# A change to a kernel

A Trainium2 kernel in raw Bass. Each change is traced through the code before it is run; then its result is given, and at the end why.

## The inputs

The reference program's inputs, by name, type and shape:

~~~text
x: float32 [16, 128, 1024]
ctx_4096: float32 [16, 128, 1024]
mask_SxS2_bk0: bool [128, 128]
L0_xattn_w_q: float32 [1024, 1024]
L0_xattn_w_k: float32 [256, 1024]
L0_xattn_w_v: float32 [256, 1024]
L0_xattn_w_out: float32 [1024, 1024]
L0_ffn_w12: float32 [2048, 1024]
L0_ffn_b12: float32 [2048]
L0_ffn_w3: float32 [1024, 1024]
L0_ffn_b3: float32 [1024]
~~~

## The kernel

This version passes the check below. Parts that the changes do not touch are left out, as marked.

~~~python
from contextlib import ExitStack
import concourse.bass as bass
from concourse import mybir
F32 = mybir.dt.float32
F16 = mybir.dt.float16
BF16 = mybir.dt.bfloat16
U32 = mybir.dt.uint32
U8 = mybir.dt.uint8
ALU = mybir.AluOpType
ACT = mybir.ActivationFunctionType
AX_X = mybir.AxisListType.X
RMAX = bass.bass_isa.ReduceOp.max
P = 128
D = 1024
KC = D // P
SEQ = 128
HEADS, GROUPS, DH = 32, 8, 32
HPG = HEADS // GROUPS
KV = GROUPS * DH
TOK = 16 * SEQ
U = 2
AB = U * SEQ
NB = TOK // AB
FB = 512
NF = TOK // FB
FT = FB // P
M = D
MC = M // P
HALF = 512
EPS = 1e-5
VW = DH + 2
EXPONENT = 0x7F800000
MASKED = -(2.0 ** 100)
XN_SCALE = 2.0 ** 8
W_SCALE = 2.0 ** 13
Q_FACTOR = 2.0 ** -13 * DH ** -0.5
KV_FACTOR = 2.0 ** -20
C_SCORE = 2.0 ** -14
C_OUT = 2.0 ** -19
C_HID = 2.0 ** -21
C_FFN = 2.0 ** -26
NDMA_STACK = 12
def xattn_ffn(nc, x, ctx_t, mask, wq_t, wk_t, wv_t, wo_t, w12_t, b12_t, w3_t, b3_row, out):
    x_blocks = x.rearrange("(b u p) d -> b p u d", b=NB, p=P)
    x1_dram = nc.dram_tensor("x1_scratch", (TOK, D), F32, kind="Internal").ap()
# ... lines 46 to 48 left out
    def at(blocks, i):
        return blocks[bass.ds(i, 1)].rearrange("o p u d -> (o p) u d")
    with ExitStack() as stack:
        def sb(name, shape, dt):
            return stack.enter_context(nc.sbuf_tensor(name, shape, dt))
        def sem(name):
            return stack.enter_context(nc.semaphore(name))
# ... lines 56 to 59 left out
        def carve(arena, at_, n, dt=F16):
            w = n * (2 if dt is F32 else 1)
            v = arena[:, at_:at_ + w]
            return (v.bitcast(dt) if dt is F32 else v), at_ + w
# ... lines 64 to 96 left out
        score = sb("score", [P, 4, U, HPG * SEQ], F32)
# ... lines 98 to 104 left out
        yn = yn.rearrange("p (s c n) -> p s c n", s=2, c=KC)
        hid, o = carve(arena_work, o, 2 * MC * FB)
        hid = hid.rearrange("p (s c n) -> p s c n", s=2, c=MC)
        y_res, o = carve(arena_work, o, FT * D, F32)
        y_res = y_res.rearrange("p (u d) -> p u d", u=FT)
        assert o <= arena_work.shape[1], o
        silu = prob_t[:, :, :, :, :].rearrange("p a b c d -> p (a b c d)")[:, 0:2 * 2 * FB].bitcast(F32) \
            .rearrange("p (r n) -> p r n", r=2)
        gated = score[:, 0, :, :]
        b3_all = score[:, 2, :, :].rearrange("p u n -> p (u n)")
        ident = sb("ident", [P, P], F32)
        mask_u8 = sb("mask_u8", [P, SEQ], U8)
        mask_add = sb("mask_add", [P, SEQ], F32)
        b12 = sb("b12", [P, 2 * MC], F32)
        b2_scaled = sb("b2_scaled", [P, MC], F32)
        NW = 5 + 2 + 4 + MC + 4
        NSCALE = NW - (MC - 1)
        CH_K, CH_V, CH_O = 3, 6, 7
        CH_12, CH_3 = CH_O + 4, CH_O + 4 + MC
        w_max = sb("w_max", [P, NSCALE], F32)
        w_top = sb("w_top", [P, NSCALE], F32)
        w_exp = sb("w_exp", [P, NSCALE], F32)
        w_inv = sb("w_inv", [P, NSCALE], F32)
        w_scale = sb("w_scale", [P, NSCALE], F32)
        ctx_max = sb("ctx_max", [P, 1], F32)
# ... lines 130 to 145 left out
        row_max = sb("row_max", [P, 4, U * HPG], F32)
        neg_max = sb("neg_max", [P, 4, U * HPG], F32)
# ... lines 148 to 156 left out
        bank = [stack.enter_context(nc.psum_tensor(f"bank{i}", [P, HALF], F32)) for i in range(8)]
        B_SCORE, B_TURN, B_AV, B_ATTN_T, B_DENSE = bank[0:2], bank[2:4], bank[4], bank[5], bank[6:8]
        B_FFN = bank[4:8]
        B_XT = bank[0:4]
        s_mask, s_b12, s_b3 = sem("mask_loaded"), sem("b12_loaded"), sem("b3_loaded")
        s_wload = [sem(f"weights_loaded_{i}") for i in range(8)]
        s_wload += [sem(f"weights_loaded_{i}") if i in (11, 14, 15) else None for i in range(8, 16)]
        s_wlook, s_w12max, s_w12init = sem("w12_looked_at"), sem("w12_max_step"), sem("w12_max_init")
        s_wmax, s_wtop, s_wscale = sem("w_max_done"), sem("w_top_done"), sem("w_scale_done")
        s_wrow, s_wone, s_ctxrow, s_ctxone = sem("w_max_turned"), sem("w_one_done"), sem("ctx_turned"), sem("ctx_one_done")
        s_whi, s_wready = sem("w_hi_done"), sem("w_ready")
        s_wscaled, s_wpool = sem("w_scaled_on_pool"), sem("w_ready_on_pool")
        s_ident, s_vinit, s_ones = sem("ident_done"), sem("v_init_done"), sem("ones_done")
        s_xfirst = sem("first_row_tile_loaded")
        s_xload, s_ctxload, s_xres = sem("x_loaded"), sem("ctx_loaded"), sem("x_res_loaded")
        s_ctxmax, s_ctxtop, s_ctxscale = sem("ctx_max_done"), sem("ctx_top_done"), sem("ctx_scale_done")
        s_ctxhi, s_ctx = sem("ctx_hi_done"), sem("ctx_ready")
        s_norm, s_stat, s_var, s_rstd = sem("norm_done"), sem("stats_done"), sem("var_done"), sem("rstd_done")
        s_xt, s_xthi, s_xn = sem("x_turned"), sem("xn_hi_done"), sem("xn_ready")
        s_dense, s_dhi, s_dread = sem("dense_done"), sem("dense_hi_done"), sem("dense_read")
        s_qst = [sem("q_stack_loaded_0"), sem("q_stack_loaded_1")]
        s_kst = sem("k_stack_loaded")
        s_score, s_sread, s_neg, s_prob = sem("score_done"), sem("score_read"), sem("neg_max_done"), sem("prob_done")
        s_pt, s_pthi, s_ptread = sem("prob_turned"), sem("prob_t_hi_done"), sem("prob_t_ready")
        s_av, s_inv, s_avread = sem("av_done"), sem("inv_sum_done"), sem("attn_ready")
# ... lines 182 to 193 left out
        def dense0(t):
            return 0 if isinstance(t, int) and t == 0 else 16 * t - 4
        STEPS = GROUPS + 4
        CTX_SCALE_AT = 2
        ROWS_AT, ROWS_AT_END = GROUPS, 6
        FIRST = (0, 1, 2, 3, 6, 7, 8, 9, 4, 5, 10, 11)
        def ch_q(m):
            return (0, 1, 2, 2, 4, 4, 5, 5)[m]
        def parts(n):
            return 2 if n in (2, 4, 5) else 1
        def parts_before(n):
            return sum(parts(k) for k in range(n))
        def place(t, unit):
            return FIRST[unit] if isinstance(t, int) and t == 0 else unit
        def alone(engine):
            engine.sem_inc(s_alone, 1)
        chunks = []
        def q_pair(m, slot):
            chunks.append((ch_q(m), wq_t[m:m + 2].rearrange("k p n -> p k n"), slot, 2,
                           wq[:, 0, m:m + 2].rearrange("p m c o -> p (m c) o"),
                           wq[:, 1, m:m + 2].rearrange("p m c o -> p (m c) o")))
# ... lines 215 to 237 left out
        def stage(n):
            _, _, slot, width, _, _ = chunks[n]
            if slot >= 8:
                return arena_in[:, 4096 * (slot - 8):4096 * (slot - 7)].bitcast(F32)
            if slot >= 4:
                flat = score[:, :, :, :].rearrange("p m u n -> p (m u n)")
                return flat[:, (slot - 4) * 1024:(slot - 4 + width) * 1024]
            return wstage[:, slot * 1024:(slot + width) * 1024]
        def scale_of(n):
            return n if n <= CH_12 else CH_12 if n < CH_3 else n - (MC - 1)
        def col(n):
            return slice(scale_of(n), scale_of(n) + 1)
        W_OUT_SUM_AT = {0: CH_O, 1: CH_O + 1, 5: CH_O + 2, 6: CH_O + 3}
        W_OUT_TOP_AT = {2: CH_O, 3: CH_O + 1, 6: CH_O + 2, 7: CH_O + 3}
        W_OUT_AT = {3: CH_O, 4: CH_O + 1, 7: CH_O + 2, 8: CH_O + 3}
        TOP_ORDER = (0, 1, "ctx", 2, 3, 4, 5, 6)
        def top_bank(n):
            return (B_AV, B_ATTN_T)[TOP_ORDER.index(n) % 2] if n in TOP_ORDER else B_ATTN_T
# ... lines 256 to 258 left out
        def ready(n, part=None):
            if n in W12_ON_POOL:
                return s_wpool, W12_ON_POOL.index(n) + 1
            whole = sum(parts(k) for k in range(n) if k not in W12_ON_POOL)
            return s_wready, whole + (parts(n) if part is None else part + 1)
        def half_of(n, part):
            _, _, _, width, hi, lo = chunks[n]
            src = stage(n)
            if parts(n) == 1:
                return src.rearrange("p (c o) -> p c o", c=KC), hi, lo
            src = src.rearrange("p (c o) -> p c o", c=2 * KC)[:, KC * part:KC * part + KC]
            return src, hi[:, KC * part:KC * part + KC], lo[:, KC * part:KC * part + KC]
        def split_in(t):
            if isinstance(t, int) and t == 1:
                return W_OUT_AT
            if isinstance(t, int) and t == NB - 1:
                return W12_AT
            if isinstance(t, int) and t == NB:
                return W12_AT_END
            return {}
        def rows_dst(t):
            if isinstance(t, int) and t >= NB:
                return yn[:, :, :, AB * (t - NB):AB * (t - NB) + AB]
            return xn
        @block.sync
        def _(sp):
            def load_chunk(n):
                for last in sorted(set(w_arrival[n][0])):
                    sp.wait_ge(*ready(last))
                if n == CH_12 + 2:
                    sp.wait_ge(s_dense, dense0(NB - 1) + GROUPS)
                if n in (CH_12 + 5, CH_12 + 6):
                    sp.wait_ge(s_dense, dense0(NB - 1) + GROUPS + 4)
                dst = stage(n) if parts(n) == 1 else stage(n).rearrange("p (k n) -> p k n", k=2)
                sp.dma_start(dst, chunks[n][1]).then_inc(s_wload[chunks[n][2]], 16)
            def load_ctx(t):
                sp.wait_ge(s_ctx, 4 * t)
                alone(sp)
                sp.dma_start(ctx_in[:, :], ctx_t[bass.ds(t, 1)].rearrange("o p n -> (o p) n")).then_inc(s_ctxload, 16)
            def stack_q(t, half):
                sp.wait_ge(s_dread, dense0(t) + place(t, 4 * half + 3) + 1)
                for j in range(HPG):
                    for r, part in ((0, 0), (1, 1), (2, 0)):
                        sp.dma_start(q_stack[DH * r:DH * r + DH, 4 * half:4 * half + 4, j, :],
                                     q_part[DH * j:DH * j + DH, half, part]).then_inc(s_qst[half], 16)
            def stack_k(t):
                sp.wait_ge(s_dread, dense0(t) + place(t, GROUPS + 1) + 1)
                for g in range(4):
                    for r, part in ((0, 0), (1, 0), (2, 1)):
                        sp.dma_start(k_stack[DH * r:DH * r + DH, :, g, :],
                                     k_part[DH * g:DH * g + DH, part]).then_inc(s_kst, 16)
            def load_x(t):
                sp.wait_ge(s_xt, 4 * t)
                alone(sp)
                rows = at(x1_blocks, t - NB) if isinstance(t, int) and t >= NB else at(x_blocks, t)
                sp.dma_start(x_in, rows).then_inc(s_xload, 16)
            def store_x1(t):
                sp.wait_ge(s_dread, dense0(t + 1) if not (isinstance(t, int) and t == NB) else dense0(t) + 4)
                alone(sp)
                sp.dma_start(at(x1_blocks, t - 1), x_res).then_inc(s_x1, 16)
                if not (isinstance(t, int) and t == NB):
                    sp.wait_ge(s_x1, 16 * t)
                    alone(sp)
                    sp.dma_start(x_res, at(x_blocks, t)).then_inc(s_xres, 16)
            def iteration(t, early=(), late=(), tail=()):
                load_x(t + 1)
                for n in early:
                    load_chunk(n)
                for half in range(2):
                    sp.wait_ge(s_score, 16 * (t - 1) + 8 * half + 8)
                    alone(sp)
                    stack_q(t, half)
                    if half == 0 and not (isinstance(t, int) and t == NB - 1):
                        load_ctx(t + 1)
                for n in late:
                    load_chunk(n)
                sp.wait_ge(s_score, 16 * t)
                alone(sp)
                stack_k(t)
                for n in tail:
                    load_chunk(n)
# ... lines 340 to 346 left out
            load_x(1)
            sp.dma_start(mask_u8[:, :], mask).then_inc(s_mask, 16)
            stack_q(0, 0)
            load_ctx(1)
# ... lines 351 to 393 left out
            load_chunk(CH_3 + 1)
            sp.wait_ge(s_pt, 16 * NB)
            sp.dma_start(b3_all, b3_row.broadcast_to([P, D])).then_inc(s_b3, 16)
            sp.wait_ge(s_dense, dense0(NB) + 4)
            sp.dma_start(y_res, at(x1_ffn, 0)).then_inc(s_yres, 16)
# ... lines 399 to 403 left out
        def _(pool):
            def top(n):
                pool.wait_ge(s_wmax, scale_of(n) + 1)
                pool.partition_all_reduce(w_top[:, col(n)], w_max[:, col(n)], P, RMAX).then_inc(s_wtop, 1)
            def chunk_lo(n):
                _, _, _, _, hi, lo = chunks[n]
                i = W12_ON_POOL.index(n)
                src = stage(n)
                pool.wait_ge(s_whi, parts_before(n) + 1)
                pool.tensor_tensor(src, src, w_scale[:, col(n)].broadcast_to([P, src.shape[1]]), ALU.mult)\
                    .then_inc(s_wscaled, 1)
                pool.wait_ge(s_wscaled, i + 1)
                pool.tensor_tensor(lo, src.rearrange("p (c o) -> p c o", c=KC), hi, ALU.subtract)\
                    .then_inc(s_wpool, 1)
            def root(n, r):
                pool.wait_ge(s_var, n + 1)
                pool.tensor_tensor(rstd[:, r:r + 1], var_scaled[:, r:r + 1], minus_half[:, :], ALU.pow)\
                    .then_inc(s_rstd, 1)
            def split_ctx(t, k):
# ... lines 423 to 425 left out
                if k == 0:
                    pool.wait_ge(s_ctxscale, t + 1)
                    if not (isinstance(t, int) and t == 0):
                        pool.wait_ge(s_dense, dense0(t))
                pool.tensor_tensor(hi, ctx_in[:, cols], spread, ALU.mult).then_inc(s_ctxhi, 1)
                pool.wait_ge(s_ctxhi, 8 * t + 2 * k + 1)
                pool.tensor_tensor(ctx_in[:, cols], ctx_in[:, cols], spread, ALU.mult).then_inc(s_ctxhi, 1)
                pool.wait_ge(s_ctxhi, 8 * t + 2 * k + 2)
                pool.tensor_tensor(lo, ctx_in[:, cols], hi, ALU.subtract).then_inc(s_ctx, 1)
            def iteration(t, tops=(), los=(), los_after=()):
                if not (isinstance(t, int) and t == NB):
                    for k in range(4):
                        split_ctx(t, k)
                for n in tops:
                    top(n)
                for n in los:
                    chunk_lo(n)
                for u in range(U):
                    root(2 * t + 2 + u, u)
                for n in los_after:
                    chunk_lo(n)
            pool.memset(ident[:, :], 0.0).then_inc(s_ident, 1)
            pool.wait_ge(s_ident, 1)
            pool.affine_select(out=ident[:, :], in_=ident[:, :], compare_op=ALU.not_equal, fill=1.0, base=0,
# ... lines 450 to 470 left out
            def ffn_block(f, prefetch):
                for u in range(FT):
                    if isinstance(f, int) and f == 0:
                        top(CH_3 + u)
                    if prefetch:
                        root(2 * NB + FT * (f + 1) + u, u % 2)
                pool.wait_ge(s_yres, 16 * f + 16)
                for u in range(FT):
                    ins = pool.tensor_tensor(y_res[:, u], y_res[:, u], b3_all, ALU.add)
                ins.then_inc(s_yresb, 1)
            ffn_block(0, True)
            with pool.Fori(1, NF - 1) as f:
# ... lines 483 to 485 left out
        def _(act):
            w12_free = {CH_12: GROUPS, CH_12 + 4: GROUPS + 1, CH_12 + 5: GROUPS + 2, CH_12 + 6: GROUPS + 4}
            def high(n, part=0):
                slot = chunks[n][2]
                src, hi, _ = half_of(n, part)
                act.wait_ge(s_wload[slot], w_arrival[n][1])
                act.wait_ge(s_wscale, scale_of(n) + 1)
                if n in (CH_12 + 3, CH_12 + 6, CH_12 + 7):
                    act.wait_ge(*ready(n - 1))
                if n in w12_free:
                    act.wait_ge(s_dense, dense0(NB - 1) + w12_free[n])
                if n == CH_3:
                    act.wait_ge(s_dense, dense0(NB) + 4)
                act.activation(hi, src, ACT.Copy, scale=w_scale[:, col(n)]).then_inc(s_whi, 1)
            def chunk_sum(n):
                _, _, slot, _, hi, _ = chunks[n]
                act.wait_ge(s_wload[slot], w_arrival[n][1])
                act.activation(hi.bitcast(BF16), stage(n).rearrange("p (c o) -> p c o", c=KC * parts(n)), ACT.Abs,
                               accum_out=w_max[:, col(n)]).then_inc(s_wmax, 1)
            def turned_hi(t):
                for q in range(4):
                    u, h = q // 2, q % 2
                    act.wait_ge(s_xt, 4 * t + q + 1)
                    if q == 0 and isinstance(t, int) and t == NB:
                        for r in range(2):
                            act.wait_ge(s_qst[r], 16 * NDMA_STACK * NB)
                    if q == 0 and not (isinstance(t, int) and t in (0, NB + 1)):
                        act.wait_ge(s_dense, dense0(t - 1) + place(t - 1, GROUPS - 1) + 1)
                    act.activation(rows_dst(t)[:, 0, 4 * h:4 * h + 4, P * u:P * u + P],
                                   B_XT[q][:, :].rearrange("p (c n) -> p c n", c=4), ACT.Copy).then_inc(s_xthi, 1)
            def q_hi(t, m):
                if m % 4 == 0 and not (isinstance(t, int) and t == 0):
                    act.wait_ge(s_qst[m // 4], 16 * NDMA_STACK * t)
                act.wait_ge(s_dense, dense0(t) + place(t, m) + 1)
                act.activation(q_part[:, m // 4, 0, m % 4], B_DENSE[m % 2][:, 0:AB], ACT.Copy,
                               scale=Q_FACTOR).then_inc(s_dhi, 1)
            def k_hi(t, b):
                if b == 0 and not (isinstance(t, int) and t == 0):
                    act.wait_ge(s_kst, 16 * NDMA_STACK * t)
                act.wait_ge(s_dense, dense0(t) + place(t, GROUPS + b) + 1)
                act.activation(k_part[:, 0, b], B_DENSE[b][:, 0:AB], ACT.Copy, scale=KV_FACTOR).then_inc(s_dhi, 1)
            def v_hi(t, u, attend):
                if u == 0 and attend:
                    act.wait_ge(s_av, 8 * t)
                act.wait_ge(s_dense, dense0(t) + place(t, GROUPS + 2 + u) + 1)
                act.activation(v_aug[:, 0, u, :, 0:DH], B_DENSE[u][:, 0:KV].rearrange("p (g w) -> p g w", g=GROUPS),
                               ACT.Copy, scale=KV_FACTOR).then_inc(s_dhi, 1)
            def exps(a, m, u):
                act.wait_ge(s_neg, 8 * a + m + 1)
                for j in range(HPG):
                    s = score[:, m % 4, u, SEQ * j:SEQ * j + SEQ]
                    ins = act.activation(s, s, ACT.Exp, bias=neg_max[:, m % 4, HPG * u + j:HPG * u + j + 1],
                                         scale=c_score[:, m:m + 1])
                ins.then_inc(s_prob, 1)
            def prob_hi(a, m):
                for u in range(U):
                    if u == 0 and m >= 2:
                        act.wait_ge(s_av, 8 * a + m - 1)
                    act.wait_ge(s_pt, 16 * a + 2 * m + u + 1)
                    act.activation(prob_t[:, m % 2, 0, u], B_TURN[u][:, :], ACT.Copy).then_inc(s_pthi, 1)
            def attn_hi(t, m):
                a = t - 1
                act.wait_ge(s_ot, 8 * a + m + 1)
                if m == 0:
                    act.wait_ge(s_dense, dense0(t))
                act.activation(attn_t[:, 0, m], B_ATTN_T[:, 0:AB], ACT.Copy).then_inc(s_othi, 1)
            def iteration(t, project, attend):
                a = t - 1
                split = split_in(t)
                for s in range(STEPS):
                    if attend and 1 <= s <= GROUPS:
                        exps(a, s - 1, 0)
                    if attend and 2 <= s < GROUPS + 2:
                        prob_hi(a, s - 2)
                    if s in split:
                        high(split[s])
                    if attend and 4 <= s:
                        attn_hi(t, s - 4)
                    if project and 1 <= s <= GROUPS:
                        q_hi(t, s - 1)
                    if attend and 1 <= s <= GROUPS:
                        exps(a, s - 1, 1)
                    if project and s in (GROUPS + 1, GROUPS + 2):
                        k_hi(t, s - GROUPS - 1)
                    if isinstance(t, int) and t == 1 and s in W_OUT_SUM_AT:
                        chunk_sum(W_OUT_SUM_AT[s])
                if project:
                    v_hi(t, 0, attend)
                    v_hi(t, 1, attend)
                turned_hi(t + 1)
                if STEPS in split:
                    high(split[STEPS])
            chunk_sum(0)
            chunk_sum(1)
# ... lines 580 to 614 left out
            def y_hi(f):
                for q in range(8):
                    act.wait_ge(s_yt, 8 * (f - 1) + q + 1)
                    if q == 0:
                        act.wait_ge(s_h, 16 * f)
                    act.activation(yn[:, 0, 4 * (q % 2):4 * (q % 2) + 4, P * (q // 2):P * (q // 2) + P],
                                   B_XT[q % 4][:, :].rearrange("p (c n) -> p c n", c=4), ACT.Copy).then_inc(s_ythi, 1)
# ... lines 622 to 642 left out
        def _(pe):
            def turn_top(n):
                pe.wait_ge(s_wmax, n + 1)
                if n in TOP_ORDER:
                    k = TOP_ORDER.index(n)
                    if k >= 2 and TOP_ORDER[k - 2] == "ctx":
                        pe.wait_ge(s_ctxscale, 1)
                    elif k >= 2:
                        pe.wait_ge(s_wscale, TOP_ORDER[k - 2] + 1)
                else:
                    pe.wait_ge(s_wscale, n)
                pe.transpose(top_bank(n)[0:1, 0:P], w_max[:, col(n)], ident[:, :]).then_inc(s_wrow, 1)
            def spread_top(n):
                pe.wait_ge(s_wone, n + 1)
                pe.matmul(top_bank(n)[:, 0:1], ones[:, :], w_one[:, n:n + 1], start=True, stop=True).then_inc(s_wtop, 1)
            def turn_ctx_top(t):
                pe.wait_ge(s_ctxmax, t + 1)
                if isinstance(t, int) and t == 0:
                    pe.wait_ge(s_wscale, 2)
                dst = top_bank("ctx") if isinstance(t, int) and t == 0 else B_AV
                pe.transpose(dst[0:1, 0:P], ctx_max[:, :], ident[:, :]).then_inc(s_ctxrow, 1)
            def spread_ctx_top(t):
                pe.wait_ge(s_ctxone, t + 1)
                dst = top_bank("ctx") if isinstance(t, int) and t == 0 else B_AV
                pe.matmul(dst[:, 0:1], ones[:, :], ctx_one[:, :], start=True, stop=True).then_inc(s_ctxtop, 1)
            def product(dst, lhs, rhs, before=None):
                for c in range(KC):
                    if before:
                        before(c)
                    for n, (a, b) in enumerate(((0, 0), (0, 1), (1, 0))):
                        ins = pe.matmul(dst, lhs(a, c), rhs(b, c), start=(c == 0 and n == 0),
                                        stop=(c == KC - 1 and n == 2))
                return ins
            def dense(t, k, dst, lhs, rhs, before=None):
                if not (isinstance(t, int) and t == 0 and k < 2):
                    pe.wait_ge(s_dread, dense0(t) + k - 1)
                product(dst, lhs, rhs, before).then_inc(s_dense, 1)
            def q_proj(t, m, before=None):
                if isinstance(t, int) and t == 0:
                    pe.wait_ge(*ready(ch_q(m), m % 2 if parts(ch_q(m)) == 2 else None))
                if m == 0:
                    pe.wait_ge(s_xn, 4 * t + 4)
                dense(t, place(t, m), B_DENSE[m % 2][:, 0:AB], lambda s, c: wq[:, s, m, c], lambda s, c: xn[:, s, c],
                      before)
            def k_proj(t, b, before=None):
                if b == 0:
                    pe.wait_ge(s_ctx, 4 * t + 4)
                    if isinstance(t, int) and t == 0:
                        pe.wait_ge(*ready(CH_K))
                dense(t, place(t, GROUPS + b), B_DENSE[b][:, 0:AB], lambda s, c: wk[:, s, c, P * b:P * b + P],
                      lambda s, c: ctx[:, s, c], before)
            def v_proj(t, u):
                if isinstance(t, int) and t == 0:
                    pe.wait_ge(*ready(CH_V))
                dense(t, place(t, GROUPS + 2 + u), B_DENSE[u][:, 0:KV], lambda s, c: ctx[:, s, c, P * u:P * u + P],
                      lambda s, c: wv[:, s, c])
            def scores(t, m):
                a = t - 1
                if m == 0:
                    pe.wait_ge(s_kst, 16 * NDMA_STACK * t)
                    pe.wait_ge(s_xn, 4 * t + 4)
                if m % 4 == 0:
                    pe.wait_ge(s_qst[m // 4], 16 * NDMA_STACK * t)
                for u in range(U):
                    if m >= 1:
                        pe.wait_ge(s_sread, 16 * a + 2 * m + u - 1)
                    for j in range(HPG):
                        ins = pe.matmul(B_SCORE[u][:, SEQ * j:SEQ * j + SEQ],
                                        q_stack[0:3 * DH, m, j, SEQ * u:SEQ * u + SEQ],
                                        k_stack[0:3 * DH, m // 4, m % 4, SEQ * u:SEQ * u + SEQ],
                                        start=True, stop=True)
                    ins.then_inc(s_score, 1)
            def turn_prob(a, m):
                for u in range(U):
                    pe.wait_ge(s_prob, 16 * a + 2 * m + u + 1)
                    if m >= 1:
                        pe.wait_ge(s_ptread, 16 * a + 2 * m + u - 1)
                    for j in range(HPG):
                        ins = pe.transpose(B_TURN[u][:, SEQ * j:SEQ * j + SEQ],
                                           score[:, m % 4, u, SEQ * j:SEQ * j + SEQ], ident[:, :])
                    ins.then_inc(s_pt, 1)
            def weigh(t, m):
                a = t - 1
# ... lines 726 to 730 left out
                for u in range(U):
                    for j in range(HPG):
                        dst = B_AV[:, VW * (HPG * u + j):VW * (HPG * u + j) + VW]
                        for n, (p, v) in enumerate(((0, 0), (0, 1), (1, 0))):
                            ins = pe.matmul(dst, prob_t[:, m % 2, p, u, SEQ * j:SEQ * j + SEQ], v_aug[:, v, u, m],
                                            start=(n == 0), stop=(n == 2))
                ins.then_inc(s_av, 1)
            def turn_attn(a, m, with_top=None):
                pe.wait_ge(s_avread, 8 * a + m + 1)
                if m >= 1:
                    pe.wait_ge(s_otread, 8 * a + m)
                if with_top is not None:
                    pe.wait_ge(s_wscale, with_top + 1)
                for u in range(U):
                    ins = pe.transpose(B_ATTN_T[:, P * u:P * u + P], attn[:, m % 2, P * u:P * u + P], ident[:, :])
                ins.then_inc(s_ot, 1)
            def turn_x(t, attend):
                for q in range(4):
                    u, h = q // 2, q % 2
                    if q == 2 and isinstance(t, int) and t == 0:
                        turn_top(0)
                    if h == 0:
                        pe.wait_ge(s_norm, 2 * t + u + 1)
                    if attend and q == 0:
                        pe.wait_ge(s_sread, 16 * (t - 1))
                    if attend and q == 2:
                        pe.wait_ge(s_ptread, 16 * (t - 1))
                    for c in range(4):
                        ins = pe.transpose(B_XT[q][:, P * c:P * c + P],
                                           x_in[:, u, P * (4 * h + c):P * (4 * h + c) + P], ident[:, :])
                    ins.then_inc(s_xt, 1)
            def out_proj(t, q, k):
                a = t - 1
                h, u = q // 2, q % 2
                if q == 0:
                    pe.wait_ge(s_otread, 8 * a + 8)
                if isinstance(t, int) and t == 1 and u == 0:
                    pe.wait_ge(*ready(CH_O + 2 * h + 1))
                dense(t, k, B_DENSE[q % 2][:, :], lambda s, c: attn_t[:, s, c, P * u:P * u + P],
                      lambda s, c: wo[:, h, s, c])
            def iteration(t, project, attend):
                a = t - 1
                for s in range(STEPS):
                    if not project and s < 4:
                        out_proj(t - 1, s, 12 + s)
                    if attend and s < GROUPS:
                        scores(t, s)
                    if isinstance(t, int) and t == 1 and s in W_OUT_TOP_AT:
                        if s >= 5:
                            pe.wait_ge(s_otread, s - 4)
                        turn_top(W_OUT_TOP_AT[s])
                    if project and s == CTX_SCALE_AT - 1:
                        turn_ctx_top(t)
                    if project and s == CTX_SCALE_AT:
                        spread_ctx_top(t)
                    if attend and 2 <= s < GROUPS + 2:
                        turn_prob(a, s - 2)
                    if attend and 3 <= s < GROUPS + 3:
                        weigh(t, s - 3)
                    if isinstance(t, int) and t == 1 and s in W_OUT_TOP_AT:
                        spread_top(W_OUT_TOP_AT[s])
                    if attend and 4 <= s:
                        turn_attn(a, s - 4, W_OUT_TOP_AT.get(s) if isinstance(t, int) and t == 1 else None)
                    if project:
                        if s < GROUPS:
                            q_proj(t, s)
                        elif s < GROUPS + 2:
                            k_proj(t, s - GROUPS)
                        else:
                            v_proj(t, s - GROUPS - 2)
                turn_x(t + 1, attend)
                if not (isinstance(t, int) and t == NB - 1):
                    for q in range(4):
                        out_proj(t, q, 12 + q if project else q)
# ... lines 805 to 811 left out
            def top_in(n):
                def before(c):
                    if c == 3:
                        turn_top(n)
                    if c == 6:
                        spread_top(n)
                return before
# ... lines 819 to 823 left out
            spread_top(2)
            q_proj(0, 2, top_in(CH_K))
            q_proj(0, 3)
            k_proj(0, 0, top_in(4))
            k_proj(0, 1)
            q_proj(0, 4, top_in(5))
            q_proj(0, 5)
            q_proj(0, 6, top_in(CH_V))
            q_proj(0, 7)
            turn_x(1, False)
            for u in range(U):
                v_proj(0, u)
            iteration(1, True, True)
            with pe.Fori(2, NB - 1) as t:
                iteration(t, True, True)
            iteration(NB - 1, True, True)
            iteration(NB, False, True)
            def turn_y(f, half):
                for q in range(4 * half, 4 * half + 4):
                    u, h = q // 2, q % 2
                    if h == 0:
                        pe.wait_ge(s_norm, 2 * NB + FT * f + u + 1)
                    if q >= 4:
                        pe.wait_ge(s_yn, 8 * (f - 1) + q - 3)
                    for c in range(4):
                        ins = pe.transpose(B_XT[q % 4][:, P * c:P * c + P],
                                           y_in[:, u, P * (4 * h + c):P * (4 * h + c) + P], ident[:, :])
                    ins.then_inc(s_yt, 1)
            def ffn_block(f, prefetch):
                start = isinstance(f, int) and f == 0
# ... lines 854 to 883 left out
                    def last_hidden(c):
                        if q == 0 and c == KC - 1:
                            pe.wait_ge(s_hid, 8 * f + MC)
# ... lines 887 to 895 left out
        def _(dve):
            links = [0]
            def link(ins):
                ins.then_inc(s_chain, 1)
                links[0] += 1
                dve.wait_ge(s_chain, links[0])
            def chunk_max(n):
                slot = chunks[n][2]
                dve.wait_ge(s_wload[slot], w_arrival[n][1])
                dve.tensor_reduce(w_max[:, col(n)], stage(n), AX_X, ALU.max, apply_absolute_value=True)\
                   .then_inc(s_wmax, 1)
            def chunk_scale(n):
                c = col(n)
                if n < CH_12:
                    dve.wait_ge(s_wrow, n + 1)
                    dve.tensor_reduce(w_one[:, n:n + 1], top_bank(n)[0:1, 0:P], AX_X, ALU.max).then_inc(s_wone, 1)
                dve.wait_ge(s_wtop, scale_of(n) + 1)
                link(dve.tensor_scalar(w_top[:, c], top_bank(n)[:, 0:1] if n < CH_12 else w_top[:, c], 2.0 ** -100,
                                       None, ALU.max))
                link(dve.tensor_scalar(w_exp[:, c].bitcast(U32), w_top[:, c].bitcast(U32), EXPONENT, None,
                                       ALU.bitwise_and))
                link(dve.reciprocal(w_inv[:, c], w_exp[:, c]))
                dve.tensor_scalar(w_scale[:, c], w_inv[:, c], W_SCALE, None, ALU.mult).then_inc(s_wscale, 1)
            def chunk_lo(n, part=0):
                src, hi, lo = half_of(n, part)
                dve.wait_ge(s_whi, parts_before(n) + part + 1)
                dve.scalar_tensor_tensor(out=lo, in0=src, scalar=w_scale[:, col(n)], in1=hi,
                                         op0=ALU.mult, op1=ALU.subtract).then_inc(s_wready, 1)
            def row_stats(row_tile, n, r):
                for h in range(2):
                    ins = dve.bn_stats(stats[:, h, :], row_tile[:, HALF * h:HALF * h + HALF])
                ins.then_inc(s_stat, 1)
                dve.wait_ge(s_stat, 2 * n + 1)
                alone(dve)
                dve.bn_aggr(moments[:, r], stats[:, :, :].rearrange("p a b -> p (a b)")).then_inc(s_stat, 1)
                dve.wait_ge(s_stat, 2 * n + 2)
                dve.tensor_scalar(var_scaled[:, r:r + 1], moments[:, r, 1:2], EPS,
                                  XN_SCALE ** -2, ALU.add, ALU.mult).then_inc(s_var, 1)
            def normalise(row_tile, n, r):
                dve.wait_ge(s_rstd, n + 1)
                dve.tensor_scalar(row_tile, row_tile, moments[:, r, 0:1], rstd[:, r:r + 1],
                                  ALU.subtract, ALU.mult).then_inc(s_norm, 1)
            def turned_lo(t):
                for q in range(4):
                    u, h = q // 2, q % 2
                    dve.wait_ge(s_xthi, 4 * t + q + 1)
                    dst = (slice(None), slice(4 * h, 4 * h + 4), slice(P * u, P * u + P))
                    dve.tensor_tensor(rows_dst(t)[:, 1][dst], B_XT[q][:, :].rearrange("p (c n) -> p c n", c=4),
                                      rows_dst(t)[:, 0][dst], ALU.subtract).then_inc(s_xn, 1)
            def low(dst, src, factor, hi, n_hi):
                dve.wait_ge(s_dhi, n_hi)
                dve.scalar_tensor_tensor(out=dst, in0=src, scalar=factor, in1=hi, op0=ALU.mult, op1=ALU.subtract)\
                   .then_inc(s_dread, 1)
            def q_lo(t, m):
                low(q_part[:, m // 4, 1, m % 4], B_DENSE[m % 2][:, 0:AB], Q_FACTOR,
                    q_part[:, m // 4, 0, m % 4], 12 * t + place(t, m) + 1)
            def k_lo(t, b):
                low(k_part[:, 1, b], B_DENSE[b][:, 0:AB], KV_FACTOR, k_part[:, 0, b], 12 * t + place(t, GROUPS + b) + 1)
            def v_lo(t, u):
                low(v_aug[:, 1, u, :, 0:DH], B_DENSE[u][:, 0:KV].rearrange("p (g w) -> p g w", g=GROUPS), KV_FACTOR,
                    v_aug[:, 0, u, :, 0:DH], 12 * t + place(t, GROUPS + 2 + u) + 1)
            def row_maxima(a, m):
                for u in range(U):
                    if u == 0 and m >= 4:
                        dve.wait_ge(s_pt, 16 * a + 2 * m - 6)
                    dve.wait_ge(s_score, 16 * a + 2 * m + u + 1)
                    alone(dve)
                    for j in range(HPG):
                        ins = dve.tensor_tensor_reduce(
                            score[:, m % 4, u, SEQ * j:SEQ * j + SEQ], B_SCORE[u][:, SEQ * j:SEQ * j + SEQ],
                            mask_add[:, :], 1.0, MASKED * 2, ALU.add, ALU.max,
                            row_max[:, m % 4, HPG * u + j:HPG * u + j + 1])
                    ins.then_inc(s_sread, 1)
                dve.wait_ge(s_sread, 16 * a + 2 * m + 2)
                dve.tensor_scalar(neg_max[:, m % 4, :], row_max[:, m % 4, :], c_neg[:, m:m + 1], None, ALU.mult)\
                   .then_inc(s_neg, 1)
            def prob_lo(a, m):
                for u in range(U):
                    dve.wait_ge(s_pthi, 16 * a + 2 * m + u + 1)
                    dve.tensor_tensor(prob_t[:, m % 2, 1, u], B_TURN[u][:, :], prob_t[:, m % 2, 0, u], ALU.subtract)\
                       .then_inc(s_ptread, 1)
            def divide(a, m):
                av = B_AV[:, 0:VW * U * HPG].rearrange("p (h w) -> p h w", w=VW)
                dve.wait_ge(s_av, 8 * a + m + 1)
                dve.reciprocal(inv_sum[:, :].rearrange("p (h o) -> p h o", o=1), av[:, :, DH:DH + 1])\
                   .then_inc(s_inv, 1)
                dve.wait_ge(s_inv, 8 * a + m + 1)
                if m >= 2:
                    dve.wait_ge(s_ot, 8 * a + m - 1)
                dve.tensor_tensor(attn[:, m % 2, :].rearrange("p (h w) -> p h w", w=DH), av[:, :, 0:DH],
                                  inv_sum[:, :].rearrange("p (h o) -> p h o", o=1).broadcast_to([P, U * HPG, DH]),
                                  ALU.mult).then_inc(s_avread, 1)
            def attn_lo(a, m):
                dve.wait_ge(s_othi, 8 * a + m + 1)
                dve.tensor_tensor(attn_t[:, 1, m], B_ATTN_T[:, 0:AB], attn_t[:, 0, m], ALU.subtract)\
                   .then_inc(s_otread, 1)
# ... lines 992 to 1006 left out
            def output_scales(t):
                dve.tensor_scalar(c_out[:, :], out_base[:, :], ctx_exp_kept[:, 0:1], None, ALU.mult)\
                   .then_inc(s_cout, 1)
                dve.wait_ge(s_cout, t)
            def residual(t, q, k):
                h, u = q // 2, q % 2
                if q == 0:
                    dve.wait_ge(s_xres, 16 * t)
                dve.wait_ge(s_dense, dense0(t) + k + 1)
                for n in range(2):
                    cols = x_res[:, u, HALF * h + 256 * n:HALF * h + 256 * n + 256]
                    ins = dve.scalar_tensor_tensor(out=cols, in0=B_DENSE[q % 2][:, 256 * n:256 * n + 256],
                                                   scalar=c_out[:, 2 * h + n:2 * h + n + 1], in1=cols,
                                                   op0=ALU.mult, op1=ALU.add)
                ins.then_inc(s_dread, 1)
            def block_scales(t):
                if isinstance(t, int) and t == NB:
                    dve.wait_ge(s_prob, 16 * (t - 1))
                else:
                    dve.wait_ge(s_dread, dense0(t))
                dve.tensor_scalar(c_score[:, :], score_base[:, :], ctx_exp[:, 0:1], None, ALU.mult)
                dve.tensor_scalar(c_neg[:, :], score_base[:, :], ctx_exp[:, 0:1], -1.0, ALU.mult, ALU.mult)
                dve.tensor_scalar(ctx_exp_kept[:, :], ctx_exp[:, :], 1.0, None, ALU.mult).then_inc(s_scales, 1)
                dve.wait_ge(s_scales, t)
            def ctx_max_of(t):
                dve.wait_ge(s_ctxload, 16 * t + 16)
                dve.tensor_reduce(ctx_max[:, :], ctx_in[:, :], AX_X, ALU.max, apply_absolute_value=True)\
                   .then_inc(s_ctxmax, 1)
            def ctx_one_of(t):
                dve.wait_ge(s_ctxrow, t + 1)
                src = top_bank("ctx") if isinstance(t, int) and t == 0 else B_AV
                dve.tensor_reduce(ctx_one[:, :], src[0:1, 0:P], AX_X, ALU.max).then_inc(s_ctxone, 1)
            def ctx_scale_of(t):
                dve.wait_ge(s_ctxtop, t + 1)
                src = top_bank("ctx") if isinstance(t, int) and t == 0 else B_AV
                dve.tensor_scalar(ctx_top[:, :], src[:, 0:1], 2.0 ** -100, None, ALU.max).then_inc(s_ctxstep, 1)
                dve.wait_ge(s_ctxstep, 3 * t + 1)
                dve.tensor_scalar(ctx_exp[:, :].bitcast(U32), ctx_top[:, :].bitcast(U32), EXPONENT, None,
                                  ALU.bitwise_and).then_inc(s_ctxstep, 1)
                dve.wait_ge(s_ctxstep, 3 * t + 2)
                dve.reciprocal(ctx_inv[:, :], ctx_exp[:, :]).then_inc(s_ctxstep, 1)
                dve.wait_ge(s_ctxstep, 3 * t + 3)
                dve.tensor_scalar(ctx_scale[:, :], ctx_inv[:, :], W_SCALE, None, ALU.mult).then_inc(s_ctxscale, 1)
            def look_at_w12(t):
                dve.wait_ge(s_wlook, 16 * (t - 1))
                dve.tensor_reduce(w12_part[:, :], wstage[:, :], AX_X, ALU.max, apply_absolute_value=True)\
                   .then_inc(s_w12max, 1)
                dve.wait_ge(s_w12max, 2 * t - 3)
                top12 = w_max[:, col(CH_12)]
                dve.tensor_tensor(top12, top12, w12_part[:, :], ALU.max).then_inc(s_w12max, 1)
            def iteration(t, project, attend):
                a = t - 1
                split = split_in(t)
# ... lines 1060 to 1158 left out
            row_stats(x_in[:, 1], 3, 1)
            normalise(x_in[:, 0], 2, 0)
            q_lo(0, 7)
            normalise(x_in[:, 1], 3, 1)
            turned_lo(1)
            v_lo(0, 0)
            v_lo(0, 1)
            for m, wide in ((0, 1), (1, 1), (2, 2), (4, 2), (6, 2)):
                n = ch_q(m)
                link(dve.tensor_scalar(score_base[:, m:m + wide], w_exp[:, n:n + 1].broadcast_to([P, wide]),
                                       w_exp[:, CH_K:CH_K + 1], C_SCORE, ALU.mult, ALU.mult))
            dve.wait_ge(s_mask, 16)
            link(dve.tensor_scalar(mask_add[:, :], mask_u8[:, :], -1.0, -MASKED, ALU.add, ALU.mult))
            iteration(1, True, True)
            dve.wait_ge(s_w12init, 1)
            with dve.Fori(2, NB - 1) as t:
                iteration(t, True, True)
            iteration(NB - 1, True, True)
            dve.wait_ge(s_b12, 16)
            dve.tensor_reduce(bound[:, 1:2], b12[:, :], AX_X, ALU.max, apply_absolute_value=True).then_inc(s_bmax, 1)
            iteration(NB, False, True)
            def y_stats(f, u):
                if u == 0:
                    dve.wait_ge(s_yload, 16 * f)
                row_stats(y_in[:, u], 2 * NB + FT * f + u, u % 2)
            def y_norm(f, u):
                normalise(y_in[:, u], 2 * NB + FT * f + u, u % 2)
            def y_lo(f):
                for q in range(8):
                    dve.wait_ge(s_ythi, 8 * (f - 1) + q + 1)
                    dst = (slice(None), slice(4 * (q % 2), 4 * (q % 2) + 4), slice(P * (q // 2), P * (q // 2) + P))
                    dve.tensor_tensor(yn[:, 1][dst], B_XT[q % 4][:, :].rearrange("p (c n) -> p c n", c=4),
                                      yn[:, 0][dst], ALU.subtract).then_inc(s_yn, 1)
            def ffn_block(f, prefetch):
                start = isinstance(f, int) and f == 0
                for m in range(MC):
# ... lines 1195 to 1198 left out
                    dve.scalar_tensor_tensor(out=gated[:, m % 2], in0=B_FFN[2 * (m % 2) + 1][:, :],
                                             scalar=b2_scaled[:, m:m + 1], in1=silu[:, m % 2], op0=ALU.add,
                                             op1=ALU.mult).then_inc(s_gated, 1)
                    dve.wait_ge(s_hhi, 8 * f + m + 1)
                    dve.scalar_tensor_tensor(out=hid[:, 1, m], in0=gated[:, m % 2], scalar=hid_scale[:, 0:1],
                                             in1=hid[:, 0, m], op0=ALU.mult, op1=ALU.subtract).then_inc(s_hid, 1)
                    if start and 2 <= m < 6:
                        chunk_lo(CH_3 + m - 2)
# ... lines 1207 to 1212 left out
                if start:
                    dve.tensor_scalar(c_ffn[:, :], w_exp[:, scale_of(CH_3):NSCALE], bound[:, 5:6], C_FFN,
                                      ALU.mult, ALU.mult).then_inc(s_const3, 1)
                    dve.wait_ge(s_const3, 1)
                if prefetch:
                    y_lo(f + 1)
                dve.wait_ge(s_yresb, f + 1)
                for q in range(8):
                    u, h = q // 2, q % 2
                    dve.wait_ge(s_y, 8 * f + q + 1)
                    for k in range(2):
                        cols = y_res[:, u, HALF * h + 256 * k:HALF * h + 256 * k + 256]
                        ins = dve.scalar_tensor_tensor(out=cols, in0=B_FFN[q % 4][:, 256 * k:256 * k + 256],
                                                       scalar=c_ffn[:, 2 * h + k:2 * h + k + 1], in1=cols,
                                                       op0=ALU.mult, op1=ALU.add)
                    ins.then_inc(s_yread, 1)
            ffn_block(0, True)
            with dve.Fori(1, NF - 1) as f:
                ffn_block(f, True)
            ffn_block(NF - 1, False)
_OUT = (16, 128, 1024)
def kernel(x, ctx_4096, mask_SxS2_bk0, L0_xattn_w_q, L0_xattn_w_k, L0_xattn_w_v, L0_xattn_w_out, L0_ffn_w12,
# ... lines 1235 to 1238 left out
    def cols(w, n):
        w = np.asarray(w)
        return np.ascontiguousarray(w.reshape(w.shape[0] // n, n, KC, P).transpose(0, 3, 2, 1))\
            .reshape(w.shape[0] // n, P, KC * n)
# ... lines 1243 to 1258 left out
    args = [nc.dram_tensor(name, a.shape, mybir.dt.from_np(a.dtype), kind="ExternalInput").ap()
            for name, a in arrays.items()]
    out = nc.dram_tensor("out", (TOK, D), F32, kind="ExternalOutput").ap()
# ... lines 1262 to 1265 left out
~~~

## The check

Each version is built for the chip and then run in the instruction-level simulator with its race detector on. The run must end, and the outputs must be finite and agree with the reference within bounds. A version can fail by a data race, a semaphore race, a deadlock, NaN or inf, wrong values, a read of memory that it has not written, or a refusal by the build. The simulator fills memory that was never written with NaN and refuses most reads of bytes that still belong to an earlier tile. The race detector takes semaphore waits and drains, with what follows from them, as order. Queue order serves between TensorE's matmuls and transposes, except in the row-tile case below; on another engine it does not order a compute instruction's write after an earlier compute instruction's read, whatever the distance. It also counts as data races, when nothing orders them, two engines on one PSUM bank and 32-partition quadrant, reads included; two matmuls from different row tiles of one tiling mode into one bank and quadrant; and two Pool instructions in which different Q7 cores both read or both write the same 16 partitions, the cores being counted from each operand's start partition. A wait on an engine's compute instruction covers its earlier compute instructions. Most reads of SBUF or PSUM bytes last written under another tensor's name are refused, padding included.

## Change 1, to the kernel above

~~~diff
--- before.py
+++ after.py
@@ -114,7 +114,8 @@
         b3_all = score[:, 2, :, :].rearrange("p u n -> p (u n)")
         ident = sb("ident", [P, P], F32)
         mask_u8 = sb("mask_u8", [P, SEQ], U8)
-        mask_add = sb("mask_add", [P, SEQ], F32)
+        mask_bf = sb("mask_bf", [P, SEQ], BF16)
+        ident_bf = sb("ident_bf", [P, P], BF16)
         b12 = sb("b12", [P, 2 * MC], F32)
         b2_scaled = sb("b2_scaled", [P, MC], F32)
         NW = 5 + 2 + 4 + MC + 4
@@ -166,6 +167,7 @@
         s_wrow, s_wone, s_ctxrow, s_ctxone = sem("w_max_turned"), sem("w_one_done"), sem("ctx_turned"), sem("ctx_one_done")
         s_whi, s_wready = sem("w_hi_done"), sem("w_ready")
         s_wscaled, s_wpool = sem("w_scaled_on_pool"), sem("w_ready_on_pool")
+        s_mbf = sem("mask_bf_done")
         s_ident, s_vinit, s_ones = sem("ident_done"), sem("v_init_done"), sem("ones_done")
         s_xfirst = sem("first_row_tile_loaded")
         s_xload, s_ctxload, s_xres = sem("x_loaded"), sem("ctx_loaded"), sem("x_res_loaded")
@@ -532,9 +534,11 @@
                                ACT.Copy, scale=KV_FACTOR).then_inc(s_dhi, 1)
             def exps(a, m, u):
                 act.wait_ge(s_neg, 8 * a + m + 1)
+                if u == 0 and m >= 4:
+                    act.wait_ge(s_pt, 16 * a + 2 * m - 6)
                 for j in range(HPG):
-                    s = score[:, m % 4, u, SEQ * j:SEQ * j + SEQ]
-                    ins = act.activation(s, s, ACT.Exp, bias=neg_max[:, m % 4, HPG * u + j:HPG * u + j + 1],
+                    ins = act.activation(score[:, m % 4, u, SEQ * j:SEQ * j + SEQ],
+                                         B_SCORE[u][:, SEQ * j:SEQ * j + SEQ], ACT.Exp, bias=neg_max[:, m % 4, HPG * u + j:HPG * u + j + 1],
                                          scale=c_score[:, m:m + 1])
                 ins.then_inc(s_prob, 1)
             def prob_hi(a, m):
@@ -705,12 +709,15 @@
                     pe.wait_ge(s_qst[m // 4], 16 * NDMA_STACK * t)
                 for u in range(U):
                     if m >= 1:
-                        pe.wait_ge(s_sread, 16 * a + 2 * m + u - 1)
+                        pe.wait_ge(s_prob, 16 * a + 2 * m + u - 1)
+                    pe.matmul(B_SCORE[u][:, :].rearrange("p (j n) -> p j n", j=HPG), ident_bf[:, :],
+                              mask_bf[:, :].rearrange("p (o n) -> p o n", o=1).broadcast_to([P, HPG, SEQ]),
+                              start=True, stop=False)
                     for j in range(HPG):
                         ins = pe.matmul(B_SCORE[u][:, SEQ * j:SEQ * j + SEQ],
                                         q_stack[0:3 * DH, m, j, SEQ * u:SEQ * u + SEQ],
                                         k_stack[0:3 * DH, m // 4, m % 4, SEQ * u:SEQ * u + SEQ],
-                                        start=True, stop=True)
+                                        start=False, stop=j == HPG - 1)
                     ins.then_inc(s_score, 1)
             def turn_prob(a, m):
                 for u in range(U):
@@ -752,7 +759,7 @@
                     if h == 0:
                         pe.wait_ge(s_norm, 2 * t + u + 1)
                     if attend and q == 0:
-                        pe.wait_ge(s_sread, 16 * (t - 1))
+                        pe.wait_ge(s_prob, 16 * (t - 1))
                     if attend and q == 2:
                         pe.wait_ge(s_ptread, 16 * (t - 1))
                     for c in range(4):
@@ -833,6 +840,7 @@
             turn_x(1, False)
             for u in range(U):
                 v_proj(0, u)
+            pe.wait_ge(s_mbf, 2)
             iteration(1, True, True)
             with pe.Fori(2, NB - 1) as t:
                 iteration(t, True, True)
@@ -956,16 +964,10 @@
                     v_aug[:, 0, u, :, 0:DH], 12 * t + place(t, GROUPS + 2 + u) + 1)
             def row_maxima(a, m):
                 for u in range(U):
-                    if u == 0 and m >= 4:
-                        dve.wait_ge(s_pt, 16 * a + 2 * m - 6)
                     dve.wait_ge(s_score, 16 * a + 2 * m + u + 1)
-                    alone(dve)
-                    for j in range(HPG):
-                        ins = dve.tensor_tensor_reduce(
-                            score[:, m % 4, u, SEQ * j:SEQ * j + SEQ], B_SCORE[u][:, SEQ * j:SEQ * j + SEQ],
-                            mask_add[:, :], 1.0, MASKED * 2, ALU.add, ALU.max,
-                            row_max[:, m % 4, HPG * u + j:HPG * u + j + 1])
-                    ins.then_inc(s_sread, 1)
+                    dve.tensor_reduce(row_max[:, m % 4, HPG * u:HPG * u + HPG],
+                                      B_SCORE[u][:, :].rearrange("p (j n) -> p j n", j=HPG), AX_X,
+                                      ALU.max).then_inc(s_sread, 1)
                 dve.wait_ge(s_sread, 16 * a + 2 * m + 2)
                 dve.tensor_scalar(neg_max[:, m % 4, :], row_max[:, m % 4, :], c_neg[:, m:m + 1], None, ALU.mult)\
                    .then_inc(s_neg, 1)
@@ -1168,7 +1170,8 @@
                 link(dve.tensor_scalar(score_base[:, m:m + wide], w_exp[:, n:n + 1].broadcast_to([P, wide]),
                                        w_exp[:, CH_K:CH_K + 1], C_SCORE, ALU.mult, ALU.mult))
             dve.wait_ge(s_mask, 16)
-            link(dve.tensor_scalar(mask_add[:, :], mask_u8[:, :], -1.0, -MASKED, ALU.add, ALU.mult))
+            dve.tensor_copy(ident_bf[:, :], ident[:, :]).then_inc(s_mbf, 1)
+            dve.tensor_scalar(mask_bf[:, :], mask_u8[:, :], -1.0, -MASKED, ALU.add, ALU.mult).then_inc(s_mbf, 1)
             iteration(1, True, True)
             dve.wait_ge(s_w12init, 1)
             with dve.Fori(2, NB - 1) as t:
~~~

### Trace

1. The hunks, in order.
 - SBUF: `mask_add` (F32) goes. `mask_bf` and `ident_bf`, both [128,128] BF16, arrive.
 - Semaphore `s_mbf` is added.
 - ACT `exps`: input becomes `B_SCORE[u]` (PSUM banks 0 and 1), output stays `score[:, m % 4, u]`. A wait on `s_pt` is added for m >= 4, u == 0.
 - PE `scores`: the wait before m >= 1 moves from `s_sread` to `s_prob`. A mask matmul with `start=True, stop=False` covers the bank, and the four score matmuls become `start=False`.
 - PE `turn_x`: the q == 0 wait moves from `s_sread` to `s_prob`.
 - PE prologue: `pe.wait_ge(s_mbf, 2)` before `iteration(1, ...)`.
 - DVE `row_maxima`: four `tensor_tensor_reduce` become one `tensor_reduce` from PSUM. The `s_pt` wait and `alone(dve)` go.
 - DVE prologue: `ident_bf` and `mask_bf` are written, each incrementing `s_mbf`.

2. SBUF operands. `mask_bf` and `ident_bf` take 256 bytes each per partition, against 512 bytes for the removed `mask_add`, so the total is unchanged. Does anyone write them before PE reads? DVE writes both, `s_mbf` reaches 2, and PE waits for 2 before its first `scores`. The sources are `ident`, written on Pool, and `mask_u8`, covered by `dve.wait_ge(s_mask, 16)`. PE transposes with `ident` came earlier in DVE's dependency chain, through `s_xt`, `s_xthi` and `turned_lo(1)`. Closed by those waits, given that PE's wait for `ident` sits in left-out lines.

3. Values of the mask. (0 - 1) * 2^100 is -2^100, exact in BF16; (1 - 1) * 2^100 is 0. Identity times the mask gives -2^100 or zero in the FP32 bank. The score is then added, as the ALU add did before. The old floor `MASKED * 2` only seeded the max, so rows with any element are unaffected. No fault here.

4. PSUM accumulation. Is one `start=True` matmul over 512 columns followed by four `start=False` matmuls sound? The Trainium skill's PSUM page states that `first_mm` clears the bits of the whole bank over the written quadrants and sets those of its output columns, and that a later matmul without it adds where the bit is set. The mask matmul writes 4 * 128 = 512 columns, all 128 partitions, so each score matmul adds onto its 128 columns. The output is 2 KiB, exactly one bank. Contraction is 128 rows for the mask and 96 for the scores, both starting at partition 0, and both are on TensorE. The arithmetic stands.

5. Engines on banks 0 and 1. DVE reads `B_SCORE[u]` in `row_maxima(a, m)` and ACT reads it in `exps(a, m, u)`. Can the two reads meet? `exps` waits `s_neg >= 8a + m + 1`, and that increment follows `s_sread >= 16a + 2m + 2`, so both DVE reads of step m are complete. DVE's next read waits `s_score`, which follows PE's wait on `s_prob`. These chains keep ACT, DVE and PE apart on each bank.

6. WAR on `score`, `row_max` and `neg_max`. ACT now writes `score[:, m % 4]`; for m = 4, u = 0 it waits `s_pt >= 16a + 2`, which is both transposes of m = 0. For m = 7 it waits 16a + 8, those of m = 3. DVE rewrites `neg_max[:, 0]` at m = 4 after `s_score` for (4, 1), which needs `s_prob` for (3, 1), so ACT's m = 0 reads are long finished. Closed by `s_pt` and by the PE wait.

7. Count of the new PE wait. `s_prob` rises once per `exps` call in the order (0,0), (0,1), (1,0), (1,1). After (m-1, u) it holds 16a + 2(m-1) + u + 1 = 16a + 2m + u - 1, the value PE waits for. For m = 2, a = 0: u = 0 needs 3, which is exps(0, 1, 0); u = 1 needs 4, which is exps(0, 1, 1). In `turn_x`, 16(t - 1) equals 16a, the total through the previous block, which is 16(a - 1) + 16. For `turn_x(t + 1)` it is 16t, the end of the present block. The numbers match their events.

8. Is each event reachable from where PE waits? ACT's order within step s of `iteration` is: `exps(a, s - 1, 0)`, `prob_hi(a, s - 2)` for s >= 2, a possible `high`, `attn_hi`, `q_hi`, and then `exps(a, s - 1, 1)`. PE's order within step s of an iteration with `project`, the top work left aside, is: `scores(t, s)`, `turn_prob(a, s - 2)` for s >= 2, `weigh`, `turn_attn`, and the projection.

9. First trips at t = 1, a = 0.
 - s = 0: PE runs scores(1, 0) with no `s_prob` wait, then q_proj(1, 0). ACT does nothing for attention.
 - s = 1: PE scores(1, 1) u = 0 waits `s_prob >= 1`, from exps(0, 0, 0) at the head of ACT step 1. u = 1 waits 2, from exps(0, 0, 1), which stands behind q_hi(1, 0). That needs q_proj(1, 0) from PE step 0, already issued. Step 1 can proceed, with no `prob_hi` yet.
 - s = 2: PE scores(1, 2) u = 0 waits `s_prob >= 3`, from exps(0, 1, 0), first in ACT step 2, so reachable. Then u = 1 waits `s_prob >= 4`, from exps(0, 1, 1), last in ACT step 2.

10. What precedes exps(0, 1, 1) on ACT? `prob_hi(0, 0)` runs first with `act.wait_ge(s_pt, 16 * a + 2 * m + u + 1)`, that is `s_pt >= 1`. The increment comes from `turn_prob(0, 0)`, `ins.then_inc(s_pt, 1)`, which PE issues in step 2 after `scores(t, s)`. PE is stopped inside that `scores`, at u = 1, waiting for `s_prob >= 4`. So PE waits on ACT's (1, 1) exponentials, ACT waits on PE's turn of m = 0, and each lies behind the other on its own queue. The skill's overview says each engine has its own instruction stream and program counter, so neither can skip past its wait.

11. Could another increment free it? In the printed code `s_pt` rises only in `turn_prob` and `s_prob` only in `exps`. `weigh`'s left-out lines come after `turn_prob` in the same step. ACT's `iteration` is printed whole, and so is PE's. No printed line breaks the cycle. The old wait on `s_sread` depended only on DVE row maxima, which need no `prob_hi` result of the same step.

12. Middle and last trips would repeat it: at s = 5, scores u = 1 wants exps(4, 1) behind prob_hi(3), which wants turn_prob(3) after scores(5). The first meeting is t = 1, s = 2, on every schedule.

13. Weighing. Bank sharing, accumulation bits, reuse of `score` and the mask values all close. The moved wait closes a circle between PE and ACT that no timing avoids and that comes before any output is produced. The forecast is a hang.

Verdict before the run: it deadlocks (chance of passing: 3 in 100).

### Result

The version deadlocked.

~~~text
DeadlockException: Deadlock detected!
simulate(): machine quiescent with 39 timeline(s) still parked — deadlock:
  core 0 I-121: parked on SemWait { wait: SyncWait { sync_type: semaphore, id: 125, ant_name: Some("w_ready"), wait_mode: sem_ge_imm, wait_value: Some(11), wait_reg: None }, receive_overhead_ns: 0 }
  core 0 I-2314: parked on SemWait { wait: SyncWait { sync_type: semaphore, id: 157, ant_name: Some("prob_done"), wait_mode: sem_ge_imm, wait_value: Some(4), wait_reg: None }, receive_overhead_ns: 29 }
  core 0 I-512: parked on SemWait { wait: SyncWait { sync_type: semaphore, id: 138, ant_name: Some("ctx_scale_done"), wait_mode: sem_ge_imm, wait_value: Some(2), wait_reg: None }, receive_overhead_ns: 8 }
  core 0 I-7612: parked on SemWait { wait: SyncWait { sync_type: semaphore, id: 154, ant_name: Some("score_done"), wait_mode: sem_ge_imm, wait_value: Some(6), wait_reg: None }, receive_overhead_ns: 7 }
[cut]
~~~

## Trying a fix

Step 10 found it: I-2314, parked on `prob_done` at 4, is PE in scores(1, 2), u = 1. The message is cut before any `prob_turned` line. exps(a, s - 1, 1) must precede `prob_hi`; moving it keeps PE's necessary bank wait intact.

~~~diff
--- before.py
+++ after.py
@@ -560,4 +560,5 @@
                     if attend and 1 <= s <= GROUPS:
                         exps(a, s - 1, 0)
+                        exps(a, s - 1, 1)
                     if attend and 2 <= s < GROUPS + 2:
                         prob_hi(a, s - 2)
@@ -568,6 +569,4 @@
                     if project and 1 <= s <= GROUPS:
                         q_hi(t, s - 1)
-                    if attend and 1 <= s <= GROUPS:
-                        exps(a, s - 1, 1)
                     if project and s in (GROUPS + 1, GROUPS + 2):
                         k_hi(t, s - GROUPS - 1)
~~~

Both `exps` calls wait for the same `s_neg` count, so the moved one adds no dependency, and the order of `s_prob` counts stays. PE in `scores(t, s)` now needs only ACT's finished step s - 1 and DVE's maxima of s - 1. The remaining risk is that PE runs less far ahead of ACT: a `high` early in a step could wait on left-out DVE or load work placed behind later scores. A race hidden by the hang is less likely. Chance of passing: 82 in 100.

The patched version passed the check.

The run confirms that the deadlock is gone and that no race or wrong value lay behind it; it was not run on a chip. The patch cures the fault and keeps the whole change. It gives up the placing of `prob_hi`, any `high`, `attn_hi` and `q_hi` between the two `exps` calls of a step. "Needs only" in the forecast leaves out `act.wait_ge(s_pt, 16 * a + 2 * m - 6)`, which earlier TensorE work meets, and the waits of `scores` on `s_kst`, `s_xn` and `s_qst` at m = 0 and on `s_qst` at m = 4, which the patch does not touch.

## Why change 1 failed

The rule, from the code, is that each engine passes its own waits in program order, so an increment must not stand behind a wait for work that the waiting engine issues later. Before the change, `scores` waited on `s_sread`, raised in VectorE's `row_maxima`, which has no wait of its own on `prob_hi`'s `s_pthi` (VectorE's step loop is not printed).

A chip would hang too (not run): the skill gives ScalarE a strict FIFO and TensorE only LDWEIGHTS pull-ahead.

The trace in hindsight. The forecast was right. Step 10 decided it, and steps 7, 9 and 12 recount correctly: 16a + 2m + u - 1, first met at s = 2, and 10 for `exps(4, 1)` at s = 5. Step 2 leaned on left-out lines for TensorE's wait on `ident`, and step 11 noted `weigh`'s left-out lines, which lie after the decisive calls. The patched version keeps the mask matmul, both engines' reads of the score banks and the new buffers, so the doubts closed in steps 2 to 6 hold in that run.

To carry over. When a wait on one engine moves to a semaphore raised by another, walk both engines' program order from that wait: check that nothing ahead of the needed increment on the second engine waits, directly or through a third engine, for work the first engine issues after its own wait.
